# A change to a kernel

A Trainium2 kernel in raw Bass. Each change is traced through the code before it is run; then its result is given, and at the end why.

## The inputs

From the reference program:

~~~python
kernel_name = 'mk_sandwich_d1_jaxref_r8_905c07'
~~~

The reference program's inputs, by name, type and shape:

~~~text
L0_attn_x: float32 [4, 512, 256]
L0_attn_Wqkv: float32 [256, 768]
L0_attn_Wo: float32 [256, 256]
L0_ffn_wg: float32 [32, 256]
L0_ffn_w1: float32 [32, 256, 96]
L0_ffn_v1: float32 [32, 256, 96]
L0_ffn_w2: float32 [32, 96, 256]
~~~

## The kernel

This version passes the check below.

~~~python
import concourse.bass as bass
from concourse import mybir
from contextlib import ExitStack
F32 = mybir.dt.float32
F32R = mybir.dt.float32r
BF16 = mybir.dt.bfloat16
ACTF = mybir.ActivationFunctionType
ALU = mybir.AluOpType
AXX = mybir.AxisListType.X
P = 128
BATCHES, SEQ, EMB = 4, 512, 256
TOKENS = BATCHES * SEQ
TILES = TOKENS // P
QT = SEQ // P
KC = EMB // P
HEADS, HD = 16, 16
HALF = HEADS // 2
LOADS = 16 * 9
ROWS = 4 * HD + 2
VW = HD + 1
EXPERTS, TOPK, FF = 32, 8, 96
CHUNKS = TOKENS // 512
EPS = 1e-5
HIGH = P - FF
PAIR_BANKS = [[(0, 3, 0)], [(0, 2, 0), (0, 0, 384)], [(0, 1, 0), (1, 1, 256)], [(1, 3, 0)], [(1, 2, 0), (1, 0, 384)]]
NPAIR = HALF // 2
NC = len(PAIR_BANKS) * NPAIR
KPLACE = {(h, 3 - r): (w, col) for w, bank in enumerate(PAIR_BANKS) for h, r, col in bank}
RING = 2 * len(PAIR_BANKS)
CLOSE_AT = {1: 0, 2: 0, 3: 1, 4: 1, 5: 2, 6: 3, 7: 4, 8: 5, 9: 5, 10: 6, 11: 7, 12: 7, 13: 8}
PROJECT_AT = {0: 0, 1: 0, 2: 1, 3: 1, 4: 2, 5: 3, 6: 3, 7: 4}
def close_steps(pos):
    return [(i, s) for i in range(QT) for s, at in CLOSE_AT.items() if 4 + 2 * i + at == pos]
def project_steps(pos):
    return [(i, s) for i in range(QT) for s, at in PROJECT_AT.items() if 3 * i // 2 + at == pos]
def early_scores(pos):
    return [c for c in range(NC) if 4 + c * 12 // NC == pos]
def late_scores(pos):
    return [c for c in range(NC) if 15 + c * 3 // NC == pos]
def wait(engine, sem, value):
    if not isinstance(value, int) or value > 0:
        engine.wait_ge(sem, value)
def build(nc, x, wqkv, wo, wgT, w13, w2, ident, mask, rope, out):
    ctx = ExitStack()
    with ctx:
        def sb(name, shape, dt=F32):
            return ctx.enter_context(nc.sbuf_tensor(name, shape, dt))
        def sem(name):
            return ctx.enter_context(nc.semaphore(name))
        def f32(ap):
            return ap.bitcast(F32)
        qk_dram = nc.dram_tensor("qk_dram", (2, P, 4, SEQ), F32).ap()
        max_dram = nc.dram_tensor("max_dram", (2, QT, 2, HALF, P), F32).ap()
        xt = sb("xt", [P, TILES, EMB])
        x2T = sb("x2T", [P, KC, TOKENS])
        gates = sb("gates", [P, TILES, EXPERTS])
        w13f = sb("w13f", [P, 2, KC, 3 * P])
        w2f = sb("w2f", [P, 2, 2, EMB])
        w13h = sb("w13h", [P, 2, KC, 3 * P], F32R)
        w13l = sb("w13l", [P, 2, KC, 3 * P], F32R)
        w2h = sb("w2h", [P, 2, 2, EMB], F32R)
        w2l = sb("w2l", [P, 2, 2, EMB], F32R)
        half = sb("half", [P, QT])
        ph1 = ExitStack()
        ph1.__enter__()
        def sb1(name, shape, dt=F32):
            return ph1.enter_context(nc.sbuf_tensor(name, shape, dt))
        ident_f = sb1("ident_f", [P, P])
        ident_b = sb1("ident_b", [P, P], BF16)
        mask_b = sb1("mask_b", [P, P], BF16)
        wqkv_sb = sb1("wqkv_sb", [P, KC, 3 * EMB])
        wo_sb = sb1("wo_sb", [P, KC, EMB])
        wg_sb = sb1("wg_sb", [P, KC, EXPERTS])
        rope_sb = sb1("rope_sb", [P, QT, 2, 2, HD])
        ln1_stat = sb1("ln1_stat", [P, QT, 6])
        ln1_mv = sb1("ln1_mv", [P, QT, 2])
        ln1_var = sb1("ln1_var", [P, QT])
        ln1_rstd = sb1("ln1_rstd", [P, QT])
        xn = sb1("xn", [P, EMB])
        xnT = sb1("xnT", [P, KC, P])
        rope_cos = sb1("rope_cos", [P, 2, HEADS, HD])
        rope_sin = sb1("rope_sin", [P, 2, HEADS, HD])
        qkTh = sb1("qkTh", [P, 4, P], F32R)
        qkTl = sb1("qkTl", [P, 4, P], F32R)
        v_stage = sb1("v_stage", [P, QT, HEADS, HD])
        vs = sb1("vs", [P, 2, QT, NPAIR, 3, VW])
        qs = [sb1(f"qs{f}", [ROWS, HALF, SEQ], F32R) for f in range(2)]
        ks = [sb1(f"ks{f}", [ROWS, HALF, SEQ], F32R) for f in range(2)]
        probs = sb1("probs", [P, RING, 512])
        mask_f = v_stage[:, 1].rearrange("p h d -> p (h d)")[:, 0:P]
        negmax = sb1("negmax", [P, QT, HALF])
        maxhl = sb1("maxhl", [P, 2, QT, 2, HALF])
        maxT = sb1("maxT", [P, P])
        oT = sb1("oT", [P, SEQ])
        zeros = oT[P - 2:P]
        o_inv = sb1("o_inv", [P, 2, QT])
        attn_first = sb1("attn_first", [P, QT, HALF, HD])
        attn = sb1("attn", [P, QT, HEADS, HD])
        attnT = sb1("attnT", [P, 2, KC, P])
        y_sb = sb1("y_sb", [P, 2, EMB])
        xn2 = y_sb
        post_stat = sb1("post_stat", [P, 2, 6])
        post_mv = sb1("post_mv", [P, 2, 2])
        post_var = sb1("post_var", [P, 2])
        post_rstd = sb1("post_rstd", [P, 2])
        x2T_tile = sb1("x2T_tile", [P, 2, KC, P])
        logits = sb1("logits", [P, 2, EXPERTS])
        top = sb1("top", [P, 2, TOPK])
        negtop = sb1("negtop", [P, 2])
        struck = sb1("struck", [P, 2, EXPERTS])
        chosen = sb1("chosen", [P, 2, EXPERTS])
        expl = sb1("expl", [P, 2, EXPERTS])
        picked = sb1("picked", [P, 2, EXPERTS])
        gsum = sb1("gsum", [P, 2])
        ginv = sb1("ginv", [P, 2])
        ph1.close()
        xh = sb("xh", [P, KC, TOKENS], F32R)
        xl = sb("xl", [P, KC, TOKENS], F32R)
        acc = sb("acc", [P, TILES, EMB])
        silu = sb("silu", [P, 2, 2, 512])
        hid = sb("hid", [P, 4, 2, 512])
        hidh = sb("hidh", [P, 4, 2, 512], F32R)
        hidl = sb("hidl", [P, 4, 2, 512], F32R)
        fin_stat = sb("fin_stat", [P, TILES, 6])
        fin_mv = sb("fin_mv", [P, TILES, 2])
        fin_var = sb("fin_var", [P, TILES])
        fin_rstd = sb("fin_rstd", [P, TILES])
        ybuf = sb("ybuf", [P, TILES, EMB])
        bank = [ctx.enter_context(nc.psum_tensor(f"bank{n}", [P, 512], F32)) for n in range(8)]
        SCORE, WEIGH, OB, QK, XT, VB = (0, 1), (2, 3), 4, 5, 6, 7
        s_const = sem("s_const")
        s_x = sem("s_x")
        s_prep = sem("s_prep")
        s_ones = sem("s_ones")
        ln1_bn = sem("ln1_bn"); ln1_mean = sem("ln1_mean"); ln1_eps = sem("ln1_eps")
        ln1_scale = sem("ln1_scale")
        xn_ready = sem("xn_ready")
        xnT_psum = sem("xnT_psum")
        xnT_ready = sem("xnT_ready")
        qkv_psum = sem("qkv_psum")
        v_staged = sem("v_staged")
        rope_parts = sem("rope_parts")
        rope_done = sem("rope_done")
        qkT_psum = sem("qkT_psum")
        qkTh_ready = sem("qkTh_ready")
        qkTl_ready = sem("qkTl_ready")
        s_spill = sem("s_spill")
        s_load = sem("s_load")
        v_ready = sem("v_ready")
        score_psum = sem("score_psum")
        max_done = sem("max_done")
        maxh_ready = sem("maxh_ready"); maxl_ready = sem("maxl_ready")
        maxT_psum = sem("maxT_psum")
        maxT_ready = sem("maxT_ready")
        s_max_out = sem("s_max_out")
        s_max_in = sem("s_max_in")
        weigh_psum = sem("weigh_psum")
        exp_done = sem("exp_done")
        pv_psum = sem("pv_psum")
        oT_ready = sem("oT_ready")
        o_psum = sem("o_psum")
        inv_ready = sem("inv_ready")
        attn_ready = sem("attn_ready")
        joined = sem("joined")
        attnT_psum = sem("attnT_psum")
        attnT_ready = sem("attnT_ready")
        wo_psum = sem("wo_psum")
        post_bn = sem("post_bn"); post_mean = sem("post_mean"); post_eps = sem("post_eps")
        post2_bn = sem("post2_bn"); post2_mean = sem("post2_mean"); post2_eps = sem("post2_eps")
        post_scale = sem("post_scale"); post2_scale = sem("post2_scale")
        y_norm = sem("y_norm")
        x1_ready = sem("x1_ready")
        xn2_ready = sem("xn2_ready")
        xn2T_psum = sem("xn2T_psum")
        x2T_ready = sem("x2T_ready")
        router_psum = sem("router_psum")
        logits_ready = sem("logits_ready")
        top_ready = sem("top_ready"); negtop_ready = sem("negtop_ready")
        struck_ready = sem("struck_ready"); chosen_ready = sem("chosen_ready")
        expl_ready = sem("expl_ready")
        picked_ready = sem("picked_ready"); gsum_ready = sem("gsum_ready")
        ginv_ready = sem("ginv_ready"); gates_ready = sem("gates_ready")
        xh_cut = sem("xh_cut")
        xl_cut = sem("xl_cut")
        w_load = [sem("w_load0"), sem("w_load1")]
        w_split = sem("w_split")
        wh_made = sem("wh_made")
        gu_psum = sem("gu_psum")
        silu_ready = sem("silu_ready")
        hid_ready = sem("hid_ready")
        hidh_ready = sem("hidh_ready")
        hidl_ready = sem("hidl_ready")
        down_psum = sem("down_psum")
        acc_done = sem("acc_done")
        fin_bn = sem("fin_bn"); fin_mean = sem("fin_mean"); fin_eps = sem("fin_eps")
        fin_scale = sem("fin_scale"); fin_norm = sem("fin_norm"); fin_ready = sem("fin_ready")
        s_out = sem("s_out")
        s_spare = sem("s_spare")
        block = ctx.enter_context(nc.Block())
        UNITS = 2 * CHUNKS
        EFOURS = EXPERTS // 4
        def alone(engine):
            engine.sem_inc(s_spare, 1)
        @block.sync
        def _(sp):
            sp.dma_start(xt[:, 0:QT, :], x[0].rearrange("(t p) e -> p t e", p=P)).then_inc(s_x, 16)
            sp.dma_start(wqkv_sb[:], wqkv.rearrange("(c p) n -> p c n", p=P)).then_inc(s_const, 16)
            sp.dma_start(ident_f[:], ident).then_inc(s_const, 16)
            sp.dma_start(rope_sb[:], rope.rearrange("(t p) a b d -> p t a b d", p=P)).then_inc(s_const, 16)
            sp.dma_start(mask_f, mask).then_inc(s_const, 16)
            sp.dma_start(wo_sb[:], wo.rearrange("(c p) n -> p c n", p=P)).then_inc(s_const, 16)
            sp.dma_start(wg_sb[:], wgT.rearrange("(c p) n -> p c n", p=P)).then_inc(s_const, 16)
            for b in range(1, BATCHES):
                sp.wait_ge(s_x, 16 * b)
                sp.dma_start(xt[:, b * QT:(b + 1) * QT, :],
                             x[b].rearrange("(t p) e -> p t e", p=P)).then_inc(s_x, 16)
            sp.wait_ge(s_ones, 8)
            def spill(b):
                for i in range(QT):
                    t = QT * b + i
                    for c, part, ready in ((0, qkTh, qkTh_ready), (1, qkTl, qkTl_ready)):
                        sp.wait_ge(ready, t + 1)
                        alone(sp)
                        sp.dma_start(qk_dram[c, :, :, i * P:(i + 1) * P], f32(part[:])).then_inc(s_spill, 16)
                    sp.wait_ge(s_spill, 32 * t + 32)
                    alone(sp)
            def load_stacks(b, f):
                u = 2 * b + f
                wait(sp, weigh_psum, (u - 2) * NC + NC)
                alone(sp)
                sp.dma_start(f32(qs[f][4 * HD:ROWS]), zeros.unsqueeze(1).broadcast_to([2, HALF, SEQ])
                             ).then_inc(s_load, 16)
                for stack, w, cuts in ((qs[f], f, (0, 1, 0, 1)), (ks[f], 2 + f, (0, 0, 1, 1))):
                    for r, c in enumerate(cuts):
                        sp.dma_start(f32(stack[r * HD:(r + 1) * HD]),
                                     qk_dram[c, :, w, :].rearrange("(a d) t -> d a t", d=HD)).then_inc(s_load, 16)
                sp.wait_ge(s_load, LOADS * u + LOADS)
                alone(sp)
            def load_maxima(b, f):
                u = 2 * b + f
                sp.wait_ge(maxT_ready, u + 1)
                alone(sp)
                sp.dma_start(max_dram[f].rearrange("i c a t -> (i c a) t"), maxT[f * P // 2:(f + 1) * P // 2]).then_inc(s_max_out, 16)
                sp.wait_ge(s_max_out, 16 * u + 16)
                alone(sp)
                sp.dma_start(f32(qs[f][4 * HD:ROWS]).rearrange("c a (i t) -> c a i t", i=QT),
                             max_dram[f].rearrange("i c a t -> c a i t")).then_inc(s_max_in, 16)
                sp.wait_ge(s_max_in, 16 * u + 16)
                alone(sp)
            def load_experts(pair, slot):
                sp.dma_start(w13f[:, slot], w13[bass.ds(pair, 1)].rearrange("o (c p) n -> p (o c) n", p=P)
                             ).then_inc(w_load[slot], 16)
                for h, row, f0, f1 in ((0, 0, 0, FF), (1, 0, 0, HIGH), (1, P // 2, HIGH, FF)):
                    sp.dma_start(w2f[row:row + f1 - f0, slot, h],
                                 w2[bass.ds(2 * pair + h, 1), f0:f1].rearrange("o f n -> f (o n)")
                                 ).then_inc(w_load[slot], 16)
            spill(0)
            load_stacks(0, 0)
            load_maxima(0, 0)
            load_stacks(0, 1)
            load_maxima(0, 1)
            load_experts(0, 0)
            load_experts(1, 1)
            with sp.Fori(0, BATCHES - 1) as b:
                spill(b + 1)
                for f in range(2):
                    load_stacks(b + 1, f)
                    load_maxima(b + 1, f)
            with sp.Fori(0, EFOURS - 1) as ep:
                for slot in range(2):
                    sp.wait_ge(w_split, 2 * ep + slot + 1)
                    load_experts(2 * ep + 2 + slot, slot)
            for t in range(0, TILES, 2):
                sp.wait_ge(fin_ready, t + 2)
                sp.dma_start(out[t // QT, (t % QT) * P:(t % QT + 2) * P, :].rearrange("(t p) e -> p t e", p=P),
                             ybuf[:, t:t + 2, :]).then_inc(s_out, 16)
            sp.wait_ge(s_out, 8 * TILES)
        @block.gpsimd
        def _(pool):
            for k, (buffer, value) in enumerate((
                    (maxhl[:], 0.0), (oT[:], 0.0), (w2f[:], 0.0), (f32(ks[0][4 * HD:ROWS]), 1.0), (f32(ks[1][4 * HD:ROWS]), 1.0),
                    (vs[:], 0.0), (vs[:, 0, :, :, 0::2, HD], 1.0), (vs[:, 1, :, :, 0::2, HD], 1.0))):
                if k:
                    pool.wait_ge(s_ones, k)
                nc.gpsimd.memset(buffer, value).then_inc(s_ones, 1)
            pool.wait_ge(s_prep, 1)
            def project(b, i, step):
                t = b * QT + i
                if step == 5:
                    pool.wait_ge(rope_parts, t + 1)
                    nc.gpsimd.tensor_tensor(rope_cos[:], rope_cos[:], rope_sin[:], ALU.add).then_inc(rope_done, 1)
            def close(b, i, step):
                T, r = b * QT + i, i % 2
                if step == 5:
                    pool.wait_ge(post_eps, T + 1)
                    nc.gpsimd.tensor_tensor(post_rstd[:, r:r + 1], post_var[:, r:r + 1], half[:, 0:1], ALU.pow
                                            ).then_inc(post_scale, 1)
                    pool.wait_ge(y_norm, T + 1)
                    tile = xt[:, bass.ds(T, 1), :].rearrange("p o e -> p (o e)")
                    nc.gpsimd.tensor_tensor(tile, tile, y_sb[:, r], ALU.add).then_inc(x1_ready, 1)
                if step == 7:
                    pool.wait_ge(post2_eps, T + 1)
                    nc.gpsimd.tensor_tensor(post_rstd[:, r:r + 1], post_var[:, r:r + 1], half[:, 0:1], ALU.pow
                                            ).then_inc(post2_scale, 1)
            def project_batch_norm(b):
                pool.wait_ge(ln1_eps, b + 1)
                nc.gpsimd.tensor_tensor(ln1_rstd[:], ln1_var[:], half[:], ALU.pow).then_inc(ln1_scale, 1)
            def weights_low(ep, slot):
                e = 2 * ep + slot
                pool.wait_ge(wh_made, 2 * e + 2)
                nc.gpsimd.tensor_tensor(w13l[:, slot], w13f[:, slot], f32(w13h[:, slot]), ALU.subtract)
                nc.gpsimd.tensor_tensor(w2l[:, slot], w2f[:, slot], f32(w2h[:, slot]), ALU.subtract
                                        ).then_inc(w_split, 1)
            def slot(b, f, side_project, side_close, before):
                for pos in range(NC):
                    if pos == 0 and side_project is not None:
                        project_batch_norm(side_project)
                    if side_project is not None:
                        for i, s in project_steps(pos):
                            project(side_project, i, s)
                    if side_close is not None:
                        for i, s in close_steps(pos):
                            close(side_close, i, s)
            project_batch_norm(0)
            for i in range(QT):
                project(0, i, 5)
            slot(0, 0, None, None, None)
            with pool.Fori(0, BATCHES - 1) as b:
                slot(b, 1, b + 1, None, (b, 0, NPAIR - 1))
                slot(b + 1, 0, None, b, (b, 1, NPAIR - 1))
            weights_low(0, 0)
            weights_low(0, 1)
            slot(BATCHES - 1, 1, None, None, (BATCHES - 1, 0, NPAIR - 1))
            for pos in range(NC):
                for i, s in close_steps(pos):
                    close(BATCHES - 1, i, s)
            pool.wait_ge(gates_ready, TILES)
            def hidden_low(ep, n):
                u = UNITS * ep + n
                pool.wait_ge(hidh_ready, u + 1)
                nc.gpsimd.tensor_tensor(hidl[:, n % 4], hid[:, n % 4], f32(hidh[:, n % 4]), ALU.subtract
                                        ).then_inc(hidl_ready, 1)
            pool.sem_inc(hidl_ready, 2)
            hidden_low(0, 0)
            hidden_low(0, 1)
            with pool.Fori(0, EFOURS - 1) as ep:
                for n in range(2, UNITS + 2):
                    hidden_low(ep + n // UNITS, n % UNITS)
                    if n == 5:
                        weights_low(ep + 1, 0)
                weights_low(ep + 1, 1)
            for n in range(2, UNITS):
                hidden_low(EFOURS - 1, n)
            for b in range(BATCHES):
                ts = slice(b * QT, b * QT + QT)
                pool.wait_ge(fin_eps, b + 1)
                nc.gpsimd.tensor_tensor(fin_rstd[:, ts], fin_var[:, ts], half[:], ALU.pow).then_inc(fin_scale, 1)
                for t in range(b * QT, b * QT + QT):
                    pool.wait_ge(fin_norm, t + 1)
                    nc.gpsimd.tensor_tensor(ybuf[:, t, :], ybuf[:, t, :], xt[:, t, :], ALU.add
                                            ).then_inc(fin_ready, 1)
        @block.scalar
        def _(act):
            act.sem_inc(exp_done, 2)
            def project(b, i, step):
                t = b * QT + i
                if step == 2:
                    act.wait_ge(xnT_psum, t + 1)
                    wait(act, qkv_psum, t)
                    nc.scalar.copy(xnT[:], bank[XT][:, 0:EMB].rearrange("p (c n) -> p c n", c=KC)
                                   ).then_inc(xnT_ready, 1)
                if step == 4:
                    act.wait_ge(qkv_psum, t + 1)
                    if i == 0:
                        wait(act, v_ready, 4 * b)
                    nc.scalar.copy(v_stage[:, i], bank[VB][:, 0:EMB].rearrange("p (h d) -> p h d", h=HEADS)
                                   ).then_inc(v_staged, 1)
                if step == 7:
                    act.wait_ge(qkT_psum, t + 1)
                    wait(act, s_spill, 32 * t)
                    nc.scalar.copy(qkTh[:], bank[SCORE[i % 2]][:, :].rearrange("p (w n) -> p w n", w=4)
                                   ).then_inc(qkTh_ready, 1)
            def place_v(b, f):
                act.wait_ge(v_staged, QT * b + QT)
                if not isinstance(b, int):
                    act.wait_ge(pv_psum, 2 * (2 * b + f - 1) * NPAIR + 4)
                for h in range(2):
                    nc.scalar.copy(vs[:, f, :, :, 2 * h, 0:HD], v_stage[:, :, f * HALF + h:(f + 1) * HALF:2]
                                   ).then_inc(v_ready, 1)
            def maxima_out(b, f):
                u = 2 * b + f
                act.wait_ge(maxT_psum, u + 1)
                wait(act, s_max_out, 16 * u)
                rows = slice(f * P // 2, (f + 1) * P // 2)
                nc.scalar.copy(maxT[rows], bank[SCORE[0]][rows, 0:P]).then_inc(maxT_ready, 1)
            def close(b, i, step):
                T, r = b * QT + i, i % 2
                if step == 2:
                    act.wait_ge(attnT_psum, T + 2)
                    nc.scalar.copy(attnT[:, r], bank[QK][:, 0:EMB].rearrange("p (c n) -> p c n", c=KC)
                                   ).then_inc(attnT_ready, 1)
                if step == 9:
                    act.wait_ge(xn2T_psum, T + 1)
                    xn2T = bank[XT][:, 0:EMB].rearrange("p (c n) -> p c n", c=KC)
                    nc.scalar.copy(x2T_tile[:, r], xn2T)
                    nc.scalar.copy(x2T[:, :, bass.ds(T * P, P)], xn2T).then_inc(x2T_ready, 1)
                if step == 11:
                    act.wait_ge(router_psum, T + 1)
                    nc.scalar.copy(logits[:, r], bank[XT][:, EMB:EMB + EXPERTS]).then_inc(logits_ready, 1)
                if step == 13:
                    act.wait_ge(negtop_ready, T + 1)
                    nc.scalar.activation(expl[:, r], logits[:, r], ACTF.Exp, bias=negtop[:, r:r + 1]
                                         ).then_inc(expl_ready, 1)
            def exponentials(b, f, c):
                u = 2 * b + f
                n = u * NC + c
                act.wait_ge(weigh_psum, n + 1)
                if c % 5 == 0:
                    act.wait_ge(pv_psum, 2 * (u * NPAIR + c // 5) + 2)
                nc.scalar.activation(probs[:, c % RING], bank[WEIGH[c % 2]][:, :], ACTF.Exp).then_inc(exp_done, 1)
            def copy_transposed(b, f, p):
                n = (2 * b + f) * NPAIR + p
                act.wait_ge(pv_psum, 2 * n + 6)
                nc.scalar.copy(oT[0:2 * VW], bank[OB][0:2 * VW, :]).then_inc(oT_ready, 1)
            def weights_high(ep, slot):
                act.wait_ge(w_load[slot], 64 * ep + 64)
                alone(act)
                nc.scalar.copy(w13h[:, slot], w13f[:, slot]).then_inc(wh_made, 1)
                nc.scalar.copy(w2h[:, slot], w2f[:, slot]).then_inc(wh_made, 1)
            def slot(b, f, side_project, side_close, before):
                for pos in range(NC):
                    if side_project is None and f == 0 and pos == 4:
                        place_v(b, 1)
                    exponentials(b, f, pos)
                    if pos == 1 and before is not None:
                        copy_transposed(*before)
                    if pos > 5 and pos % 5 == 1:
                        copy_transposed(b, f, pos // 5 - 1)
                    if side_project is not None:
                        for i, s in project_steps(pos):
                            project(side_project, i, s)
                        if pos == NC - 1:
                            place_v(side_project, 0)
                    if side_close is not None:
                        for i, s in close_steps(pos):
                            close(side_close, i, s)
                    if side_project is None and f == 0 and pos == 16:
                        maxima_out(b, 1)
                    if side_project is not None and pos == 18:
                        maxima_out(side_project, 0)
            for pos in range(NC):
                for i, s in project_steps(pos):
                    project(0, i, s)
            place_v(0, 0)
            maxima_out(0, 0)
            slot(0, 0, None, None, None)
            with act.Fori(0, BATCHES - 1) as b:
                slot(b, 1, b + 1, None, (b, 0, NPAIR - 1))
                slot(b + 1, 0, None, b, (b, 1, NPAIR - 1))
            weights_high(0, 0)
            weights_high(0, 1)
            slot(BATCHES - 1, 1, None, None, (BATCHES - 1, 0, NPAIR - 1))
            copy_transposed(BATCHES - 1, 1, NPAIR - 1)
            for pos in range(NC):
                for i, s in close_steps(pos):
                    close(BATCHES - 1, i, s)
            act.wait_ge(gates_ready, TILES)
            for c in range(CHUNKS):
                ts = slice(c * 512, c * 512 + 512)
                nc.scalar.copy(xh[:, :, ts], x2T[:, :, ts]).then_inc(xh_cut, 1)
            def unit(ep, n):
                u = UNITS * ep + n
                act.wait_ge(gu_psum, u + 1)
                nc.scalar.activation(silu[:, n % 2, 0], bank[n % 2][:, :], ACTF.Silu)
                nc.scalar.activation(silu[P // 2:P, n % 2, 1], bank[4 + n % 2][0:P // 2, :], ACTF.Silu
                                     ).then_inc(silu_ready, 1)
                act.wait_ge(hid_ready, u + 1)
                nc.scalar.copy(hidh[:, n % 4], hid[:, n % 4]).then_inc(hidh_ready, 1)
            unit(0, 0)
            unit(0, 1)
            with act.Fori(0, EFOURS - 1) as ep:
                for n in range(2, UNITS + 2):
                    unit(ep + n // UNITS, n % UNITS)
                    if n == 5:
                        act.wait_ge(down_psum, 4 * (UNITS * ep + CHUNKS))
                        weights_high(ep + 1, 0)
                act.wait_ge(down_psum, 4 * (UNITS * ep + UNITS))
                weights_high(ep + 1, 1)
            for n in range(2, UNITS):
                unit(EFOURS - 1, n)
        @block.vector
        def _(dve):
            dve.sem_inc(max_done, 2)
            nc.vector.memset(half[:], -0.5).then_inc(s_prep, 1)
            dve.wait_ge(s_const, 16 * 6)
            nc.vector.tensor_copy(ident_b[:], ident_f[:]).then_inc(s_prep, 1)
            nc.vector.tensor_copy(mask_b[:], mask_f).then_inc(s_prep, 1)
            def tile_of(buf, T):
                return buf[:, bass.ds(T, 1), :].rearrange("p o e -> p (o e)")
            def mean_var(n, stat, mv, var, src, s_bn, s_mean, s_eps):
                alone(dve)
                nc.vector.bn_stats(stat, src).then_inc(s_bn, 1)
                dve.wait_ge(s_bn, n + 1)
                alone(dve)
                nc.vector.bn_aggr(mv, stat).then_inc(s_mean, 1)
                dve.wait_ge(s_mean, n + 1)
                nc.vector.tensor_scalar(var, mv[:, 1:2], EPS, None, ALU.add).then_inc(s_eps, 1)
            def batch_norm_stats(b):
                dve.wait_ge(s_x, 16 * b + 16)
                alone(dve)
                for i in range(QT):
                    nc.vector.bn_stats(ln1_stat[:, i], tile_of(xt, b * QT + i)).then_inc(ln1_bn, 1)
                dve.wait_ge(ln1_bn, QT * b + QT)
                alone(dve)
                for i in range(QT):
                    nc.vector.bn_aggr(ln1_mv[:, i], ln1_stat[:, i]).then_inc(ln1_mean, 1)
                dve.wait_ge(ln1_mean, QT * b + QT)
                nc.vector.tensor_scalar(ln1_var[:], ln1_mv[:, :, 1], EPS, None, ALU.add).then_inc(ln1_eps, 1)
            def project(b, i, step):
                t = b * QT + i
                if step == 0:
                    if i == 0:
                        dve.wait_ge(ln1_scale, b + 1)
                    wait(dve, xnT_psum, t)
                    nc.vector.tensor_scalar(xn[:], tile_of(xt, t), ln1_mv[:, i, 0:1], ln1_rstd[:, i:i + 1],
                                            ALU.subtract, ALU.mult).then_inc(xn_ready, 1)
                if step == 4:
                    dve.wait_ge(qkv_psum, t + 1)
                    wait(dve, qkT_psum, t)
                    qk = bank[QK][:, :].rearrange("p (w h d) -> p w h d", w=2, h=HEADS)
                    cos = rope_sb[:, i, 0].unsqueeze(2)
                    sin = rope_sb[:, i, 1].unsqueeze(2)
                    nc.vector.tensor_tensor(rope_cos[:], qk, cos.broadcast_to([P, 2, HEADS, HD]), ALU.mult)
                    for o in range(2):
                        last = nc.vector.tensor_tensor(rope_sin[:, :, :, o::2], qk[:, :, :, 1 - o::2],
                                                       sin[:, :, :, o::2].broadcast_to([P, 2, HEADS, HD // 2]), ALU.mult)
                    last.then_inc(rope_parts, 1)
                if step == 7:
                    dve.wait_ge(qkTh_ready, t + 1)
                    wait(dve, s_spill, 32 * t)
                    nc.vector.tensor_tensor(qkTl[:], bank[SCORE[i % 2]][:, :].rearrange("p (w n) -> p w n", w=4),
                                            f32(qkTh[:]), ALU.subtract).then_inc(qkTl_ready, 1)
            def row_maxima(b, f, c):
                u = 2 * b + f
                dve.wait_ge(score_psum, u * NC + c + 1)
                if c == 0:
                    wait(dve, maxl_ready, u)
                places = PAIR_BANKS[c % 5]
                h0 = 2 * (c // 5)
                S = bank[SCORE[c % 2]]
                if len(places) == 2 and places[0][1] == places[1][1]:
                    i = places[0][1]
                    last = nc.vector.tensor_reduce(negmax[:, i, h0:h0 + 2], S[:, :].rearrange("p (a l) -> p a l", a=2),
                                                   AXX, ALU.max, negate=True)
                else:
                    for h, i, col in places:
                        last = nc.vector.tensor_reduce(negmax[:, i, h0 + h:h0 + h + 1], S[:, col:col + P * (i + 1)],
                                                       AXX, ALU.max, negate=True)
                last.then_inc(max_done, 1)
            def cut_maxima(b, f):
                u = 2 * b + f
                dve.wait_ge(max_done, u * NC + NC + 2)
                wait(dve, maxT_psum, u)
                nc.vector.tensor_copy(maxhl[:, f, :, 0, :].bitcast(F32R), negmax[:]).then_inc(maxh_ready, 1)
                dve.wait_ge(maxh_ready, u + 1)
                nc.vector.tensor_tensor(maxhl[:, f, :, 1, :], negmax[:], maxhl[:, f, :, 0, :], ALU.subtract
                                        ).then_inc(maxl_ready, 1)
            def normalise(b, f, p):
                n = (2 * b + f) * NPAIR + p
                dve.wait_ge(o_psum, n + 1)
                O = bank[OB][:, :].rearrange("p (i n) -> p i n", i=QT)[:, :, 0:2 * VW].rearrange("p i (a v) -> p a i v", a=2)
                wait(dve, attn_ready, n)
                nc.vector.reciprocal(o_inv[:], O[:, :, :, HD]).then_inc(inv_ready, 1)
                goal = attn[:, :, HALF + 2 * p:HALF + 2 * p + 2] if f == 1 else attn_first[:, :, 2 * p:2 * p + 2]
                dve.wait_ge(inv_ready, n + 1)
                nc.vector.tensor_tensor(goal.rearrange("p i a d -> p a i d"), O[:, :, :, 0:HD],
                                        o_inv[:].unsqueeze(3).broadcast_to([P, 2, QT, HD]), ALU.mult
                                        ).then_inc(attn_ready, 1)
            def join_halves(b):
                dve.wait_ge(attn_ready, (2 * b + 1) * NPAIR)
                dve.wait_ge(attnT_psum, QT * b + 1)
                nc.vector.tensor_copy(attn[:, :, 0:HALF], attn_first[:]).then_inc(joined, 1)
            def close(b, i, step):
                T, r = b * QT + i, i % 2
                if step == 4:
                    dve.wait_ge(wo_psum, T + 1)
                    mean_var(T, post_stat[:, r], post_mv[:, r], post_var[:, r:r + 1], bank[VB][:, 0:EMB],
                             post_bn, post_mean, post_eps)
                if step == 5:
                    dve.wait_ge(post_scale, T + 1)
                    nc.vector.tensor_scalar(y_sb[:, r], bank[VB][:, 0:EMB], post_mv[:, r, 0:1], post_rstd[:, r:r + 1],
                                            ALU.subtract, ALU.mult).then_inc(y_norm, 1)
                if step == 6:
                    dve.wait_ge(x1_ready, T + 1)
                    mean_var(T, post_stat[:, r], post_mv[:, r], post_var[:, r:r + 1], tile_of(xt, T),
                             post2_bn, post2_mean, post2_eps)
                if step == 7:
                    dve.wait_ge(post2_scale, T + 1)
                    nc.vector.tensor_scalar(xn2[:, r], tile_of(xt, T), post_mv[:, r, 0:1], post_rstd[:, r:r + 1],
                                            ALU.subtract, ALU.mult).then_inc(xn2_ready, 1)
                if step == 12:
                    dve.wait_ge(logits_ready, T + 1)
                    alone(dve)
                    nc.vector.max(top[:, r], logits[:, r]).then_inc(top_ready, 1)
                    dve.wait_ge(top_ready, T + 1)
                    nc.vector.tensor_scalar(negtop[:, r:r + 1], top[:, r, 0:1], -1.0, None, ALU.mult
                                            ).then_inc(negtop_ready, 1)
                    nc.vector.match_replace(struck[:, r], top[:, r], logits[:, r], -3.0e38).then_inc(struck_ready, 1)
                    dve.wait_ge(struck_ready, T + 1)
                    nc.vector.tensor_tensor(chosen[:, r], struck[:, r], logits[:, r], ALU.not_equal
                                            ).then_inc(chosen_ready, 1)
                if step == 13:
                    dve.wait_ge(expl_ready, T + 1)
                    dve.wait_ge(chosen_ready, T + 1)
                    nc.vector.tensor_tensor(picked[:, r], expl[:, r], chosen[:, r], ALU.mult).then_inc(picked_ready, 1)
                    dve.wait_ge(picked_ready, T + 1)
                    nc.vector.reduce_sum(gsum[:, r:r + 1], picked[:, r], AXX).then_inc(gsum_ready, 1)
                    dve.wait_ge(gsum_ready, T + 1)
                    nc.vector.reciprocal(ginv[:, r:r + 1], gsum[:, r:r + 1]).then_inc(ginv_ready, 1)
                    dve.wait_ge(ginv_ready, T + 1)
                    nc.vector.tensor_scalar(tile_of(gates, T), picked[:, r], ginv[:, r:r + 1], None, ALU.mult
                                            ).then_inc(gates_ready, 1)
            def slot(b, f, side_project, side_close, before):
                for pos in range(NC):
                    if pos == 0 and side_project is not None:
                        batch_norm_stats(side_project)
                    if pos == 3 and before is not None:
                        normalise(*before)
                        if f == 1:
                            join_halves(b)
                    if pos > 5 and pos % 5 == 3:
                        normalise(b, f, pos // 5 - 1)
                    if side_project is not None:
                        for i, s in project_steps(pos):
                            project(side_project, i, s)
                        for c in late_scores(pos):
                            row_maxima(side_project, 0, c)
                        if pos == 17:
                            cut_maxima(side_project, 0)
                    elif f == 0:
                        for c in early_scores(pos):
                            row_maxima(b, 1, c)
                        if pos == 15:
                            cut_maxima(b, 1)
                    if side_close is not None:
                        for i, s in close_steps(pos):
                            close(side_close, i, s)
            batch_norm_stats(0)
            for pos in range(NC):
                for i, s in project_steps(pos):
                    project(0, i, s)
            for c in range(NC):
                row_maxima(0, 0, c)
            cut_maxima(0, 0)
            slot(0, 0, None, None, None)
            with dve.Fori(0, BATCHES - 1) as b:
                slot(b, 1, b + 1, None, (b, 0, NPAIR - 1))
                slot(b + 1, 0, None, b, (b, 1, NPAIR - 1))
            slot(BATCHES - 1, 1, None, None, (BATCHES - 1, 0, NPAIR - 1))
            normalise(BATCHES - 1, 1, NPAIR - 1)
            for pos in range(NC):
                for i, s in close_steps(pos):
                    close(BATCHES - 1, i, s)
            dve.wait_ge(gates_ready, TILES)
            for c in range(CHUNKS):
                ts = slice(c * 512, c * 512 + 512)
                dve.wait_ge(xh_cut, c + 1)
                nc.vector.tensor_tensor(xl[:, :, ts], x2T[:, :, ts], f32(xh[:, :, ts]), ALU.subtract
                                        ).then_inc(xl_cut, 1)
            nc.vector.memset(hid[:], 0.0)
            for c in range(2):
                nc.vector.memset(acc[:, c * TILES // 2:(c + 1) * TILES // 2], 0.0).then_inc(acc_done, 1)
            def hidden(ep, n, first=False):
                u = UNITS * ep + n
                dve.wait_ge(silu_ready, u + 1)
                if not first:
                    dve.wait_ge(hidl_ready, u - 1)
                for h, to, part, up, r0, r1 in ((0, 0, 0, 2, 0, FF), (1, 0, 0, 2, FF, P), (1, P // 2, 1, 4, P // 2, P)):
                    last = nc.vector.tensor_tensor(hid[to:to + r1 - r0, n % 4, h], silu[r0:r1, n % 2, part],
                                                   bank[up + n % 2][r0:r1, :], ALU.mult)
                last.then_inc(hid_ready, 1)
            def gather_up(ep, n, h):
                u = UNITS * ep + n
                e = 2 * (2 * ep + n // CHUNKS) + h
                c = n % CHUNKS
                for k in range(4):
                    if k % 2 == 0:
                        dve.wait_ge(down_psum, 4 * u + 2 * h + k // 2 + 1)
                        dve.wait_ge(acc_done, 4 * u + 2 * h + k // 2 + 2)
                    t = 4 * c + k
                    r = nc.vector.scalar_tensor_tensor(
                        acc[:, t, :], bank[6 + k // 2][:, (k % 2) * EMB:(k % 2 + 1) * EMB],
                        gates[:, t, bass.ds(e, 1)], acc[:, t, :], ALU.mult, ALU.add)
                    if k % 2:
                        r.then_inc(acc_done, 1)
            def final_stats(b):
                ts = range(b * QT, b * QT + QT)
                dve.wait_ge(acc_done, 4 * (UNITS * (EFOURS - 1) + CHUNKS + b + 1) + 2)
                alone(dve)
                for t in ts:
                    nc.vector.bn_stats(fin_stat[:, t], acc[:, t, :]).then_inc(fin_bn, 1)
                dve.wait_ge(fin_bn, QT * b + QT)
                alone(dve)
                for t in ts:
                    nc.vector.bn_aggr(fin_mv[:, t], fin_stat[:, t]).then_inc(fin_mean, 1)
                dve.wait_ge(fin_mean, QT * b + QT)
                nc.vector.tensor_scalar(fin_var[:, ts[0]:ts[0] + QT], fin_mv[:, ts[0]:ts[0] + QT, 1], EPS, None, ALU.add
                                        ).then_inc(fin_eps, 1)
            def final_norm(b):
                dve.wait_ge(fin_scale, b + 1)
                for t in range(b * QT, b * QT + QT):
                    nc.vector.tensor_scalar(ybuf[:, t, :], acc[:, t, :], fin_mv[:, t, 0:1], fin_rstd[:, t:t + 1],
                                            ALU.subtract, ALU.mult).then_inc(fin_norm, 1)
            dve.wait_ge(acc_done, 2)
            hidden(0, 0, first=True)
            hidden(0, 1, first=True)
            with dve.Fori(0, EFOURS - 1) as ep:
                for n in range(2, UNITS + 2):
                    gather_up(ep, n - 2, 0)
                    gather_up(ep, n - 2, 1)
                    hidden(ep + n // UNITS, n % UNITS)
            ep = EFOURS - 1
            for n in range(2, UNITS + 2):
                gather_up(ep, n - 2, 0)
                gather_up(ep, n - 2, 1)
                if n < UNITS:
                    hidden(ep, n)
                if n - 2 >= CHUNKS:
                    final_stats(n - 2 - CHUNKS)
                if n - 3 >= CHUNKS:
                    final_norm(n - 3 - CHUNKS)
            final_norm(BATCHES - 1)
        @block.tensor
        def _(pe):
            pe.sem_inc(pv_psum, 4)
            pe.sem_inc(attnT_psum, 1)
            pe.wait_ge(s_const, 16 * 6)
            pe.wait_ge(s_prep, 3)
            pe.wait_ge(s_ones, 8)
            def transpose2(dst, src):
                for c in range(KC):
                    last = nc.tensor.matmul(dst[:, c * P:(c + 1) * P], src[:, c * P:(c + 1) * P], ident_f[:],
                                            is_transpose=True, start=True, stop=True)
                return last
            def product(dst, a, w):
                for c in range(KC):
                    last = nc.tensor.matmul(dst, a[:, c], w[:, c], start=(c == 0), stop=(c == KC - 1))
                return last
            def project(b, i, step):
                t = b * QT + i
                if step == 1:
                    pe.wait_ge(xn_ready, t + 1)
                    wait(pe, xnT_ready, t)
                    transpose2(bank[XT], xn).then_inc(xnT_psum, 1)
                if step == 3:
                    pe.wait_ge(xnT_ready, t + 1)
                    wait(pe, rope_parts, t)
                    wait(pe, v_staged, t)
                    product(bank[QK][:, :], xnT, wqkv_sb[:, :, 0:2 * EMB])
                    product(bank[VB][:, 0:EMB], xnT, wqkv_sb[:, :, 2 * EMB:]).then_inc(qkv_psum, 1)
                if step == 6:
                    pe.wait_ge(rope_done, t + 1)
                    wait(pe, qkTl_ready, t)
                    for w in range(4):
                        last = nc.tensor.matmul(
                            bank[SCORE[i % 2]][:, w * P:(w + 1) * P],
                            rope_cos[:, w // 2, (w % 2) * HALF:(w % 2 + 1) * HALF].rearrange("p h d -> p (h d)"),
                            ident_f[:], is_transpose=True, start=True, stop=True)
                    last.then_inc(qkT_psum, 1)
            def add_masks(S, cols, a, w):
                first, last = cols[0] // P, cols[-1] // P
                blocks = S[:, :].rearrange("p (a n) -> p a n", n=P)[:, first:last + 1:max(last - first, 1)]
                nc.tensor.matmul(blocks, a[:], w[:].unsqueeze(1).broadcast_to([P, len(cols), P]),
                                 start=True, stop=False, skip_group_check=True)
            def scores(b, f, c):
                u = 2 * b + f
                if c == 0:
                    pe.wait_ge(s_load, LOADS * u + LOADS)
                    wait(pe, maxT_ready, u)
                pe.wait_ge(max_done, u * NC + c + 1)
                S = bank[SCORE[c % 2]]
                add_masks(S, [col + P * i for h, i, col in PAIR_BANKS[c % 5]], ident_b, mask_b)
                for h, i, col in PAIR_BANKS[c % 5]:
                    a = 2 * (c // 5) + h
                    L = P * (i + 1)
                    last = nc.tensor.matmul(S[:, col:col + L], qs[f][:, a, i * P:(i + 1) * P], ks[f][:, a, 0:L],
                                            start=False, stop=True, skip_group_check=True)
                last.then_inc(score_psum, 1)
            def transpose_maxima(b, f):
                u = 2 * b + f
                pe.wait_ge(maxl_ready, u + 1)
                wait(pe, maxT_ready, u)
                nc.tensor.matmul(bank[SCORE[0]][:, 0:P],
                                 maxhl[:].rearrange("p f i c a -> p (f i c a)"), ident_f[:],
                                 is_transpose=True, start=True, stop=True).then_inc(maxT_psum, 1)
            def weigh(b, f, c):
                u = 2 * b + f
                if c == 0:
                    pe.wait_ge(s_max_in, 16 * u + 16)
                pe.wait_ge(exp_done, u * NC + c + 1)
                S = bank[WEIGH[c % 2]]
                add_masks(S, [col for h, r, col in PAIR_BANKS[c % 5]], mask_b, ident_b)
                for h, r, col in PAIR_BANKS[c % 5]:
                    a = 2 * (c // 5) + h
                    j, N = QT - 1 - r, P * (r + 1)
                    last = nc.tensor.matmul(S[:, col:col + N], ks[f][:, a, j * P:(j + 1) * P], qs[f][:, a, j * P:],
                                            start=False, stop=True, skip_group_check=True)
                last.then_inc(weigh_psum, 1)
            def weigh_values(b, f, p, h):
                u = 2 * b + f
                n = u * NPAIR + p
                if h == 0:
                    if p == 0:
                        pe.wait_ge(v_ready, 2 * u + 2)
                    wait(pe, attn_ready, n)
                pe.wait_ge(exp_done, u * NC + 5 * p + 3 + 2 * h + 2)
                for j in range(QT):
                    w, col = KPLACE[(h, j)]
                    last = nc.tensor.matmul(
                        bank[OB][0:2 * VW, j * P:], vs[:, f, j, p, h:h + 2].rearrange("p a v -> p (a v)"),
                        probs[:, (5 * p + w) % RING, col:col + (QT - j) * P], start=(h == 0 and j == 0),
                        stop=(h == 1 and j == QT - 1), skip_group_check=True)
                last.then_inc(pv_psum, 1)
            def transpose_output(b, f, p):
                n = (2 * b + f) * NPAIR + p
                pe.wait_ge(oT_ready, n + 1)
                for i in range(QT):
                    last = nc.tensor.matmul(bank[OB][:, i * P:(i + 1) * P], oT[:, i * P:(i + 1) * P], ident_f[:],
                                            is_transpose=True, start=True, stop=True)
                last.then_inc(o_psum, 1)
            def close(b, i, step):
                T, r = b * QT + i, i % 2
                if step == 1:
                    pe.wait_ge(attn_ready, 2 * NPAIR * (b + 1))
                    pe.wait_ge(joined, b + 1)
                    if i > 0:
                        pe.wait_ge(attnT_ready, T)
                    transpose2(bank[QK], attn[:, i].rearrange("p h d -> p (h d)")).then_inc(attnT_psum, 1)
                if step == 3:
                    pe.wait_ge(attnT_ready, T + 1)
                    if i > 0:
                        pe.wait_ge(y_norm, T)
                    product(bank[VB][:, 0:EMB], attnT[:, r], wo_sb).then_inc(wo_psum, 1)
                if step == 8:
                    pe.wait_ge(xn2_ready, T + 1)
                    if i > 0:
                        pe.wait_ge(logits_ready, T)
                    transpose2(bank[XT][:, 0:EMB], xn2[:, r]).then_inc(xn2T_psum, 1)
                if step == 10:
                    pe.wait_ge(x2T_ready, T + 1)
                    product(bank[XT][:, EMB:EMB + EXPERTS], x2T_tile[:, r], wg_sb).then_inc(router_psum, 1)
            def slot(b, f, side_project, side_close, before):
                weigh(b, f, 0)
                for pos in range(NC):
                    if pos + 1 < NC:
                        weigh(b, f, pos + 1)
                    if pos == 0 and before is not None:
                        weigh_values(*before, 1)
                    if pos == 2 and before is not None:
                        transpose_output(*before)
                    if pos % 5 == 4:
                        weigh_values(b, f, pos // 5, 0)
                    if pos >= 5 and pos % 5 == 0:
                        weigh_values(b, f, pos // 5 - 1, 1)
                    if pos >= 5 and pos % 5 == 2:
                        transpose_output(b, f, pos // 5 - 1)
                    if side_project is not None:
                        for i, s in project_steps(pos):
                            project(side_project, i, s)
                        for c in late_scores(pos):
                            scores(side_project, 0, c)
                        if pos == 18:
                            transpose_maxima(side_project, 0)
                    elif f == 0:
                        for c in early_scores(pos):
                            scores(b, 1, c)
                        if pos == 16:
                            transpose_maxima(b, 1)
                    if side_close is not None:
                        for i, s in close_steps(pos):
                            close(side_close, i, s)
            for pos in range(NC):
                for i, s in project_steps(pos):
                    project(0, i, s)
            for c in range(NC):
                scores(0, 0, c)
            transpose_maxima(0, 0)
            slot(0, 0, None, None, None)
            with pe.Fori(0, BATCHES - 1) as b:
                slot(b, 1, b + 1, None, (b, 0, NPAIR - 1))
                slot(b + 1, 0, None, b, (b, 1, NPAIR - 1))
            slot(BATCHES - 1, 1, None, None, (BATCHES - 1, 0, NPAIR - 1))
            weigh_values(BATCHES - 1, 1, NPAIR - 1, 1)
            transpose_output(BATCHES - 1, 1, NPAIR - 1)
            for pos in range(NC):
                for i, s in close_steps(pos):
                    close(BATCHES - 1, i, s)
            FIRST = ((0, 0), (0, 1), (1, 0))
            SECOND = ((1, 1), (2, 0), (2, 1))
            def gate_up(ep, n, parts, first=False):
                u = UNITS * ep + n
                slot, c = n // CHUNKS, n % CHUNKS
                if (0, 0) in parts:
                    if c == 0:
                        pe.wait_ge(w_split, 2 * ep + slot + 1)
                    if not first:
                        pe.wait_ge(hid_ready, u - 1)
                for part, kc in parts:
                    for k, (w, xx) in enumerate(((w13h, xh), (w13h, xl), (w13l, xh))):
                        r = nc.tensor.matmul(bank[2 * part + n % 2][:, :], w[:, slot, kc, part * P:(part + 1) * P],
                                             xx[:, kc, c * 512:(c + 1) * 512], start=(kc == 0 and k == 0),
                                             stop=(kc == KC - 1 and k == 2))
                if (2, 1) in parts:
                    r.then_inc(gu_psum, 1)
            def down(ep, n, h):
                u = UNITS * ep + n
                slot = n // CHUNKS
                pe.wait_ge(hidh_ready, u + 1)
                pe.wait_ge(hidl_ready, u + 3)
                for k in range(4):
                    if k % 2 == 0:
                        pe.wait_ge(acc_done, 4 * u + 2 * h + k // 2 + 1)
                    dst = bank[6 + k // 2][:, (k % 2) * EMB:(k % 2 + 1) * EMB]
                    for m, (hh, w) in enumerate(((hidh, w2h), (hidh, w2l), (hidl, w2h))):
                        r = nc.tensor.matmul(dst, hh[:, n % 4, h, k * P:(k + 1) * P], w[:, slot, h, :],
                                             start=(m == 0), stop=(m == 2))
                    if k % 2:
                        r.then_inc(down_psum, 1)
            pe.wait_ge(gates_ready, TILES)
            pe.wait_ge(xl_cut, 1)
            gate_up(0, 0, FIRST + SECOND, first=True)
            pe.wait_ge(xl_cut, 2)
            gate_up(0, 1, FIRST + SECOND, first=True)
            pe.wait_ge(xl_cut, CHUNKS)
            with pe.Fori(0, EFOURS - 1) as ep:
                for n in range(2, UNITS + 2):
                    gate_up(ep + n // UNITS, n % UNITS, FIRST)
                    down(ep, n - 2, 0)
                    gate_up(ep + n // UNITS, n % UNITS, SECOND)
                    down(ep, n - 2, 1)
            ep = EFOURS - 1
            for n in range(2, UNITS + 2):
                if n < UNITS:
                    gate_up(ep, n, FIRST)
                down(ep, n - 2, 0)
                if n < UNITS:
                    gate_up(ep, n, SECOND)
                down(ep, n - 2, 1)
_INS = ['L0_attn_x', 'L0_attn_Wqkv', 'L0_attn_Wo', 'L0_ffn_wg', 'L0_ffn_w1', 'L0_ffn_v1', 'L0_ffn_w2']
def kernel(**inputs):
    import numpy as np
    import concourse.bacc as bacc
    from concourse import mybir as mb
    from concourse.bass_utils import run_bass_kernel_spmd
    x, wqkv, wo, wg, w1, v1, w2 = (np.ascontiguousarray(inputs[n]) for n in _INS)
    f = np.float32
    inv = (f(1.0) / np.power(f(10000.0), f(2.0) * np.arange(HD // 2, dtype=f) / f(HD))).astype(f)
    angle = np.outer(np.arange(SEQ, dtype=f), inv).astype(f)
    cos, sin = np.cos(angle).astype(f), np.sin(angle).astype(f)
    table = np.stack([np.repeat(cos, 2, axis=1), np.stack([-sin, sin], axis=2).reshape(SEQ, HD)], axis=1)
    rope = np.ascontiguousarray(np.stack([table * f(0.25), table], axis=2))
    arrays = {
        "x": x, "wqkv": wqkv, "wo": wo,
        "wgT": np.ascontiguousarray(wg.T),
        "w13": np.ascontiguousarray(np.concatenate(
            [w1[0::2], w1[1::2, :, :HIGH], v1[0::2], v1[1::2, :, :HIGH], w1[1::2, :, HIGH:], v1[1::2, :, HIGH:]], axis=2)),
        "w2": w2,
        "ident": np.eye(P, dtype=f),
        "mask": np.triu(np.full((P, P), -1e30, dtype=f), 1),
        "rope": rope,
    }
    nc = bacc.Bacc("TRN2", target_bir_lowering=False, num_devices=1)
    args = [nc.dram_tensor(n, a.shape, mb.dt.from_np(a.dtype), kind="ExternalInput").ap() for n, a in arrays.items()]
    args.append(nc.dram_tensor("out", (BATCHES, SEQ, EMB), mb.dt.float32, kind="ExternalOutput").ap())
    build(nc, *args)
    r = run_bass_kernel_spmd(nc, [arrays], core_ids=[0])
    return r.results[0]["out"]
~~~

## The check

Each version is built for the chip and then run in the instruction-level simulator with its race detector on. The run must end, and the outputs must be finite and agree with the reference within bounds. A version can fail by a data race, a semaphore race, a deadlock, NaN or inf, wrong values, a read of memory that it has not written, or a refusal by the build. The simulator fills memory that was never written with NaN and refuses most reads of bytes that still belong to an earlier tile.

## Change 1, to the kernel above

~~~diff
--- before.py
+++ after.py
@@ -27,7 +27,7 @@
 NC = len(PAIR_BANKS) * NPAIR
 KPLACE = {(h, 3 - r): (w, col) for w, bank in enumerate(PAIR_BANKS) for h, r, col in bank}
 RING = 2 * len(PAIR_BANKS)
-CLOSE_AT = {1: 0, 2: 0, 3: 1, 4: 1, 5: 2, 6: 3, 7: 4, 8: 5, 9: 5, 10: 6, 11: 7, 12: 7, 13: 8}
+CLOSE_AT = {1: 0, 2: 0, 3: 1, 4: 2, 5: 3, 6: 4, 7: 5, 8: 6, 9: 6, 10: 7, 11: 8, 12: 8, 13: 9}
 PROJECT_AT = {0: 0, 1: 0, 2: 1, 3: 1, 4: 2, 5: 3, 6: 3, 7: 4}
 def close_steps(pos):
     return [(i, s) for i in range(QT) for s, at in CLOSE_AT.items() if 4 + 2 * i + at == pos]
~~~

### Trace

1. The diff has one hunk. In `CLOSE_AT`, steps 4 to 13 each move one position later (step 4: 1→2, 5: 2→3, 7: 4→5, 8: 5→6, 9: 5→6, 10: 6→7, 11 and 12: 7→8, 13: 8→9), while steps 1, 2 and 3 stay at 0, 0 and 1. It affects `close` on PE, ACT, DVE and Pool: among others banks QK, VB and XT, `attnT`, `y_sb`/`xn2`, the `post_*` buffers, `x2T_tile`, `logits`, and their semaphores. No wait value changes.

2. Does every step still get issued? NC is 5·4 = 20. The last is tile 3, step 13: 4 + 6 + 9 = 19, inside `range(NC)`. Nothing is dropped.

3. Does a new cycle of waits arise? Take positions relative to tile i.
   - PE step 3 of tile i+1 (position 3) waits `y_norm` of tile i, which DVE step 5 writes at position 3. Ahead of it DVE has step 13 of i-3 and step 7 of i-1, whose needs come from PE positions already issued.
   - Pool at odd positions runs step 7 of the older tile, then step 5 of the newer one. DVE has the same order.
   - PE step 8 waits `logits_ready` of the previous tile, which ACT step 11 gives at the same position from step 10 one position earlier.
   - In the slots, `scores`, `weigh` and `transpose_maxima` precede `close` on PE, and `maxima_out` at 16 needs only PE work ahead of PE's step 8.
   
   No cycle is found.

4. Are the relations among steps 4 to 13 altered? They all move together, so `post_mv`, `post_rstd`, `logits`, `x2T_tile` and bank XT keep their mutual order. Only their order against steps 1 to 3 of later tiles moves. `attnT[:, r]` lies within steps 2 and 3, so it is unchanged.

5. Next comes `xn2 = y_sb`, two slots, r = i % 2. PE step 8 reads it: `transpose2(bank[XT][:, 0:EMB], xn2[:, r])`. DVE step 5 of tile i+2 overwrites it: `nc.vector.tensor_scalar(y_sb[:, r], ...)`. Its direct wait is `post_scale`, which Pool gives after `post_eps` from DVE step 4. That step waits `wo_psum`, from PE step 3 of tile i+2.
   - Before: step 8 of tile i at 5, step 3 of tile i+2 at 4 + 1 = 5. `close_steps` lists the lower tile first, so `wo_psum` came after the transposes of tile i.
   - Now: step 8 at 6, step 3 of tile i+2 at 5. `wo_psum` is issued before those transposes and proves nothing about them.

6. Does another chain cover it for i ≥ 1? DVE runs step 13 of tile i-1 at position 7, before step 5 of i+2. It waits `expl_ready`, whose ACT instruction follows ACT's step 9 of tile i with `act.wait_ge(xn2T_psum, T + 1)`. For tile pair 1 and 3 this closes the order.

7. For i = 0 no tile i-1 exists in the batch. In the loop slot, tile 2 step 5 falls at 4 + 4 + 3 = 11. `early_scores(11)` holds c = 12 and 13 (12·12//20 = 7). DVE first runs `row_maxima`, which waits `score_psum` from PE work issued at 11, after step 8 of tile 0 at 10. The Trainium skill's TensorE page states that matmuls start and complete in program order, so that slot is ordered.

8. The closing loop after the last slot calls only `close(BATCHES - 1, i, s)`, with no scores. There tile 12 (i = 0) and tile 14 (i = 2) share r = 0.
   - PE: position 9 step 3 of tile 14; position 10 step 8 of tile 12, reading `xn2[:, 0]`.
   - DVE: position 9 step 7 of tile 12 (`xn2_ready` = 13) and step 5 of tile 13; position 10 step 6 of tile 13 and step 4 of tile 14; position 11 step 7 of tile 13 and step 5 of tile 14, writing `y_sb[:, 0]`.
   
   The DVE waits here, its own `post_bn`, `post_mean`, `post2_bn` and `post2_mean` apart, are `post2_scale` 13, `post_scale` 14, `x1_ready` 14, `wo_psum` 15, `post2_scale` 14 and `post_scale` 15. Pool's waits lead back to DVE alone, and `wo_psum` 15 is posted before PE's step 8 of tile 12. None follows `xn2T_psum` 13. ACT's wait on that value reaches DVE only through `logits_ready` 13 in step 12, at position 12, after the write.

9. Could PE step 3 of tile 14 carry it by its own waits? They are `attnT_ready` 15 and `y_norm` 14, both before step 8 in PE order. The write and the read stay unordered.

10. The forecast is a data race on `y_sb[:, 0]` in the final batch's closing loop, PE reading tile 12's `xn2` against DVE writing tile 14's normalised output. The missing order holds on every schedule, though the values may survive by timing. No deadlock or space fault was found ahead of it.

Verdict before the run: it fails with a data race (chance of passing: 6 in 100).

### Result

The version failed with a data race.

~~~text
RaceCondition: Single-core race (core 0)
WRITE(y_sb) without proper synchronization with prior op READ(y_sb) which is PE instruction #1493, but this WRITE is only synchronized with PE instructions through #1492.
Prior Instruction I-4585 :  PE Matmult wait:S[xn2_ready]>=13 out=[dt.float32@bank6_set:[[512, 128], [1, 128]]] in=[dt.float32@ident_f_set:[[128, 128], [1, 128]], dt.float32@y_sb_set:[[512, 128], [1, 128]]] start_tensor_calc=True stop_tensor_calc=True is_transpose=True tile_size=(128, 128) tile_position=(0, 0) 
Current Instruction I-2242 : DVE TensorScalarPtr wait:S[post_scale]>=15 out=[dt.float32@y_sb_set:[[512, 128], [1, 256]]] in=[dt.float32@bank7_set:[[512, 128], [1, 256]], dt.float32@post_mv_set:[[4, 128], [1, 1]], dt.float32@post_rstd_set:[[2, 128], [1, 1]]] op0=AluOpType.subtract reverse0=False op1=AluOpType.mult reverse1=False apply_transpose=False is_tensor_scalar_addr=False is_scalar_tensor_tensor=False is_tensor_tensor_scan=False negate_second_output=False  update:S[y_norm]++1
~~~

## Trying a fix

Step 8 found it: the unsynchronized `WRITE(y_sb)` at `post_scale` 15 is tile 14's step 5; the prior READ at `xn2_ready` 13 is tile 12's transpose. DVE needs a wait on `xn2T_psum` for the tile two back, at count `T - 1`, here 13.

~~~diff
--- before.py
+++ after.py
@@ -588,4 +588,6 @@
                              post_bn, post_mean, post_eps)
                 if step == 5:
+                    if i > 1:
+                        dve.wait_ge(xn2T_psum, T - 1)
                     dve.wait_ge(post_scale, T + 1)
                     nc.vector.tensor_scalar(y_sb[:, r], bank[VB][:, 0:EMB], post_mv[:, r, 0:1], post_rstd[:, r:r + 1],
~~~

Tile T - 2 raises `xn2T_psum` to T - 1 after its second transpose, so tiles 2 and 3 of each batch overwrite `y_sb` only after that read. The first two tiles follow earlier DVE work that already waited through `expl_ready`. PE issues the awaited step 8 one position before this DVE step, and its inputs come from earlier DVE work, so a deadlock is unlikely. A second race hidden by the first is the main remaining risk. Chance of passing: 91 in 100.

The patched version passed the check.

The run confirms that a DVE wait on `xn2T_psum` for the tile two back cures the fault; the patched version was not run on a chip. Every move in `CLOSE_AT` stays. Given up is the overlap of tile 14's normalising write with tile 12's transposes. For tile 3, and for tile 2 in the loop slots, trace steps 6 and 7 show the order already there. A `y_sb` separate from `xn2` would be another place to mend; it was not tried.

## Why change 1 failed

The deciding rule is that a wait proves only what the signalling engine had done, and what its own earlier waits had proved, when it posted the count. Before the change PE posted `wo_psum` behind the older tile's transposes, so that wait guarded the shared slot without naming it. The Trainium skill's architecture page says engines synchronize only through semaphores, so a chip is exposed too; whether bytes would be lost was not run.

The trace in hindsight. Step 8 decided it: positions 9, 10 and 11 and the waits up to `wo_psum` 15 recount correctly. Its "only through `logits_ready` 13" is too strong: ACT's step 2 of tile 15, also at 10 and after step 9 of tile 12, leads through `attnT_ready` 16 and `wo_psum` 16 to DVE's step 4 of tile 15, but that is at 12 as well, after the write.

Step 4 is false in "Only their order against steps 1 to 3 of later tiles moves". Steps 4 to 13 also move against the rest of the slot: step 5 of tile 2 goes from position 10 to 11, beside `row_maxima` for c = 12 and 13, as step 7 itself uses.

The failing run bears out step 10's forecast of a race on `y_sb`. The patched version adds only the one wait and passes, which agrees with step 3 that the moved positions make no cycle of waits.

To carry over. When steps of a software pipeline move by position, list each buffer that a later tile reuses and check that some chain of waits before its overwrite still starts from a count posted after the last read. Check the drain loop apart from the main loop, since work that ordered the pair there may be absent.
